# A change to a kernel

A Trainium2 kernel in raw Bass. Each change is traced through the code before it is run; then its result is given, and at the end why.

## The kernel

This version passes the check below. Parts that the changes do not touch are left out, as marked.

~~~python
import math
from contextlib import ExitStack
import numpy as np
import concourse.bass as bass
from concourse import mybir
ALU = mybir.AluOpType
ACT = mybir.ActivationFunctionType
AX = mybir.AxisListType
F32 = mybir.dt.float32
F32R = mybir.dt.float32r
U32 = mybir.dt.uint32
P = 128
D = 256
L = 256
KD = D // P
NT = L // P
# ... lines 17 to 24 left out
class Item:
    def __init__(self, turn, slot, per=2):
        self.turn, self.slot, self.per = turn, slot, per
        self.par = slot % 2
    @property
    def half(self):
        return self.turn * (self.per // 2) + self.slot // 2
    def ago(self, n):
        return Item(self.turn + (self.slot - n) // self.per, (self.slot - n) % self.per, self.per)
    def known(self):
        return isinstance(self.turn, int)
    def value(self):
        return self.per * self.turn + self.slot
    def before(self, n):
        return self.known() and self.value() < n
    def count(self, per, done):
        return self.turn * (self.per * per) + (self.slot * per + done)
# ... lines 42 to 50 left out
def run_steps(eng, n, stages, spare=0, per=2, peel=PEEL):
    last = max(lag for _, lag in stages)
    turns = (n - spare - peel) // per
    after = peel + turns * per
# ... lines 55 to 66 left out
def wait_apart(dve, spare, *waits):
    for semaphore, value in waits:
        dve.wait_ge(semaphore, value)
    dve.memset(spare, 0.0)
def split3(eng, out, lhs, rhs, start, stop):
    (lh, ll), (rh, rl) = lhs, rhs
    eng.matmul(out, lh, rh, start=start, stop=False)
    eng.matmul(out, lh, rl, start=False, stop=False)
    return eng.matmul(out, ll, rh, start=False, stop=stop)
def mixer_phase(nc, n_seq, signals, following, xT, x, x1, w_in, w_out, norm_w, conv_w, conv_b, A_log, D_param, dt_bias, masks):
    H, N_STATE, D_CONV, DI = 8, 64, 4, 512
    HD = DI // H
    MI = DI // P
    C_Z, C_X, C_BC, C_DT = 0, DI, 2 * DI, 2 * DI + 2 * N_STATE
    W_IN = C_DT + H
    RMS_EPS, LN_EPS = 1e-6, 1e-5
    with ExitStack() as ctx:
        def sb(name, shape, dt=F32):
            return ctx.enter_context(nc.sbuf_tensor("a_" + name, shape, dt))
        def sem(name):
            return signals.take("a_" + name)
        w_stage = sb("w_stage", [P, KD, W_IN])
        w_hi = sb("w_hi", [P, KD, C_DT], F32R)
        w_lo = sb("w_lo", [P, KD, C_DT], F32R)
        wo_stage = sb("wo_stage", [P, MI, D])
        wo_hi = sb("wo_hi", [P, MI, D], F32R)
        wo_lo = sb("wo_lo", [P, MI, D], F32R)
        nw = sb("nw", [P, MI])
        cw = sb("cw", [P, MI, D_CONV])
        cb = sb("cb", [P, MI])
        a_neg = sb("a_neg", [P, H])
        d_b = sb("d_b", [P, H])
        dtb = sb("dtb", [P, H])
        mk = sb("mk", [P, 3, P])
        upto, after, ident = mk[:, 0, :], mk[:, 1, :], mk[:, 2, :]
        spare = sb("spare", [P, 1])
        pow_half = sb("pow_half", [P, NT])
        rms_eps = sb("rms_eps", [P, NT])
        ln_eps = sb("ln_eps", [P, NT])
        xT_f = sb("xT_f", [P, 2, KD, L])
        xT_hi = sb("xT_hi", [P, 2, KD, L], F32R)
        xT_lo = sb("xT_lo", [P, 2, KD, L], F32R)
# ... lines 109 to 117 stand in the diff
        v_na = sb("v_na", [P, NT * H])
# ... lines 119 to 126 stand in the diff
        x_t = sb("x_t", [P, NT, DI])
        xd = sb("xd", [P, NT, DI])
        cx = sb("cx", [P, DI])
        rc = sb("rc", [P, 2 * H])
        t1 = sb("t1", [P, NT, DI])
        off_r = sb("off_r", [P, DI])
        t2 = sb("t2", [P, DI])
        y = sb("y", [P, 2, NT, DI])
        sq = sb("sq", [P, DI])
# ... lines 136 to 140 left out
        res = sb("res", [P, NT, D])
        st = sb("st", [P, NT, 6])
        mv = sb("mv", [P, NT, 2])
# ... lines 144 to 147 left out
        p23 = ctx.enter_context(nc.psum_tensor("a_p23", [P, 2, 512], F32))
        p45 = ctx.enter_context(nc.psum_tensor("a_p45", [P, 2, 512], F32))
        p6 = ctx.enter_context(nc.psum_tensor("a_p6", [P, 512], F32))
        p7 = ctx.enter_context(nc.psum_tensor("a_p7", [P, 512], F32))
        ps_xc = p01[:, :, :].rearrange("p b (m t) -> p (b m) t", m=2)
        ps_yT = p23[:, :, :].rearrange("p b (m t) -> p (b m) t", m=2)
        ps_bc = p6[:, 0:L]
        ps_out = p6[:, :].rearrange("p (c d) -> p c d", c=NT)
# ... lines 156 to 161 stand in the diff
        s_wout = sem("wout")
        s_whi_a = sem("whi_a")
        s_pow = sem("pow")
        s_xT_in = [sem("xT_in0"), sem("xT_in1")]
        s_x_in = [sem("x_in0"), sem("x_in1")]
# ... lines 167 to 177 stand in the diff
        W_PARTS = (slice(C_X, C_X + DI), slice(C_Z, C_Z + DI), slice(C_BC, C_DT))
        block = ctx.enter_context(nc.Block())
        @block.sync
        def _(sp):
            sp.dma_start(w_stage[:, :, :], w_in.rearrange("(k p) n -> p k n", p=P)).then_inc(s_w_in, 16)
            sp.dma_start(xT_f[:, 0, :, :], xT[:, :, 0:L]).then_inc(s_xT_in[0], 16)
            sp.dma_start(wo_stage[:, :, :], w_out.rearrange("(k p) n -> p k n", p=P)).then_inc(s_load, 16)
            sp.dma_start(nw[:, :], norm_w).then_inc(s_load, 16)
            sp.dma_start(cw[:, :, :], conv_w).then_inc(s_load, 16)
            sp.dma_start(cb[:, :], conv_b).then_inc(s_load, 16)
            sp.dma_start(a_neg[:, :], A_log.partition_broadcast(P)).then_inc(s_load, 16)
            sp.dma_start(d_b[:, :], D_param.partition_broadcast(P)).then_inc(s_load, 16)
            sp.dma_start(dtb[:, :], dt_bias.partition_broadcast(P)).then_inc(s_load, 16)
            sp.dma_start(mk[:, :, :], masks).then_inc(s_load, 16)
            def load_xT(b):
                if not b.before(2):
                    sp.wait_ge(s_xhi, b.ago(2).count(1, 1))
                    sp.wait_ge(s_xlo, b.ago(2).count(1, 1))
                    sp.wait_ge(s_small, b.ago(2).count(1, 1))
                sp.dma_start(xT_f[:, b.par, :, :], xT[:, :, bass.ds(b.value() * L, L)]).then_inc(s_xT_in[b.par], 16)
            def load_x(b):
                if not b.before(2):
                    sp.wait_ge(s_res, b.ago(2).count(NT, NT))
                sp.dma_start(x_f[:, b.par, :, :], x[bass.ds(b.value() * L, L), :].rearrange("(c p) d -> p c d", p=P)
                             ).then_inc(s_x_in[b.par], 16)
            def store(b):
                sp.wait_ge(s_x1, b.count(NT, NT))
                sp.dma_start(x1[bass.ds(b.value() * L, L), :].rearrange("(c p) d -> p c d", p=P), x1_t[:, b.par, :, :]
# ... lines 206 to 215 left out
        def _(pe):
            def pair(hi, lo, *at):
                return hi[at], lo[at]
            def in_x(b):
# ... lines 220 to 233 left out
            def in_z(b):
# ... lines 235 to 240 left out
                for c in range(NT):
                    for k in range(KD):
                        last = split3(pe, p45[:, c, :],
                                      pair(xT_hi, xT_lo, slice(None), b.par, k, slice(P * c, P * c + P)),
                                      pair(w_hi, w_lo, slice(None), k, slice(C_Z, C_Z + DI)), k == 0, k == KD - 1)
                last.then_inc(s_z, 1)
            def in_bc(b):
                if b.before(1):
                    pe.wait_ge(s_wprep, 3)
                if not b.before(3):
                    pe.wait_ge(s_res, b.ago(3).count(NT, NT))
                elif not b.before(1):
                    pe.wait_ge(s_bcc, b.ago(1).count(1, 1))
                for k in range(KD):
                    last = split3(pe, ps_bc, pair(w_hi, w_lo, slice(None), k, slice(C_BC, C_DT)),
# ... lines 256 to 293 stand in the diff
            def turn_x(b):
                pe.wait_ge(s_sx, b.count(1, 1))
                if b.known() and b.value() == n_seq - 1:
                    pe.wait_ge(s_xt, b.ago(1).count(1, 1))
                else:
                    pe.wait_ge(s_zs, b.ago(-1).count(1, 1))
                for c in range(NT):
                    for m in range(MI):
                        last = pe.transpose(p45[:, c, P * m:P * m + P], sx[:, b.par, m, P * c:P * c + P], ident)
                last.then_inc(s_T, 1)
# ... lines 304 to 319 left out
            def turn_y(b):
# ... lines 321 to 326 left out
            def out(b):
                if b.before(1):
                    pe.wait_ge(s_wout, MI + 2)
                pe.wait_ge(s_ylo, b.count(1, 1))
                if b.known() and b.value() >= n_seq - 2:
                    pe.wait_ge(s_res, b.ago(1).count(NT, NT))
                else:
                    pe.wait_ge(s_bcc, b.ago(-2).count(1, 1))
                for c in range(NT):
                    for m in range(MI):
                        last = split3(pe, ps_out[:, c, :], pair(yT_hi, yT_lo, slice(None), m, slice(P * c, P * c + P)),
# ... lines 338 to 352 stand in the diff
                    act.wait_ge(s_pow, 2)
                else:
                    act.wait_ge(s_conv, b.ago(1).count(12, 12))
                    act.wait_ge(s_sx, b.ago(1).count(1, 1))
                act.activation(xc_pad[:, :, D_CONV - 1:], ps_xc, ACT.Copy).then_inc(s_pad, 1)
                for m in range(MI):
                    last = act.activation(conv[:, m, :], ps_xc[:, m, :], ACT.Identity,
                                          bias=cb[:, m:m + 1], scale=cw[:, m, D_CONV - 1:D_CONV])
                last.then_inc(s_tap, 1)
            def squares(b):
                for c in range(NT):
                    act.wait_ge(s_y, b.count(NT, c + 1))
                    if c:
                        act.wait_ge(s_sq, b.count(NT, c))
                    elif not b.before(1):
                        act.wait_ge(s_sq, b.ago(1).count(NT, NT))
                    if not b.before(2) and c == 0:
# ... lines 370 to 380 stand in the diff
                    act.wait_ge(s_out, b.ago(1).count(1, 1))
                act.activation(yT_hi[:, :, :], ps_yT, ACT.Copy).then_inc(s_yhi, 1)
            def take_bc(b):
                act.wait_ge(s_bc, b.count(1, 1))
                if not b.before(2):
                    act.wait_ge(s_g, b.ago(2).count(1, 1))
                for w in range(2):
                    last = act.activation(bc[:, b.par, w, :], ps_bc[N_STATE * w:N_STATE * w + N_STATE, :], ACT.Copy)
                last.then_inc(s_bcc, 1)
            def exp_rc(b):
# ... lines 391 to 396 left out
            def exp_decay(c):
                def run(b):
                    act.wait_ge(s_E, b.count(NT, c + 1))
                    if not b.before(1):
                        act.wait_ge(s_mt, b.ago(1).count(NT, c + 1))
                    act.activation(e_x[:, c, :, :].rearrange("p h t -> p (h t)"),
                                   p23[:, :, :].rearrange("p b t -> p (b t)"), ACT.Exp).then_inc(s_exp, 1)
                return run
            def take_x(b):
                act.wait_ge(s_T, b.count(1, 1))
                if not b.before(1):
                    act.wait_ge(s_Y, b.ago(1).count(NT, NT))
# ... lines 409 to 419 stand in the diff
                act.wait_ge(s_dex, b.count(1, 1))
                if not b.before(1):
# ... lines 422 to 434 stand in the diff
                    dve.tensor_scalar(wo_stage[:, m, :], wo_stage[:, m, :], nw[:, m:m + 1], DI ** 0.5,
                                      ALU.mult, ALU.mult).then_inc(s_wout, 1)
                dve.wait_ge(s_wout, MI)
                dve.tensor_copy(wo_hi[:, :, :], wo_stage[:, :, :]).then_inc(s_wout, 1)
# ... lines 439 to 449 stand in the diff
                        dve.wait_ge(s_tap, b.count(1, 1))
                    for k in range(first, end):
                        for m in range(MI):
                            if k:
                                dve.wait_ge(s_conv, b.count(12, 4 * (k - 1) + m + 1))
                            dve.scalar_tensor_tensor(out=conv[:, m, :], in0=xc_pad[:, m, k:k + L],
# ... lines 456 to 467 stand in the diff
            def bias_dt(b):
                dve.wait_ge(s_small, b.count(1, 1))
                if not b.before(1):
                    dve.wait_ge(s_g, b.ago(1).count(1, 1))
                    dve.wait_ge(s_sp, b.ago(1).count(1, 1))
                dve.tensor_tensor(v_dt[:, :].rearrange("p (c h) -> p c h", c=NT),
                                  ps_dt.rearrange("p (c h) -> p c h", c=NT),
                                  dtb[:, :].unsqueeze(1).to_broadcast([P, NT, H]), ALU.add).then_inc(s_v, 1)
                dve.wait_ge(s_v, b.count(1, 1))
# ... lines 477 to 480 left out
            def mask_g(b):
                dve.wait_ge(s_g, b.count(1, 1))
                if not b.before(1):
                    dve.wait_ge(s_off, b.ago(1).count(1, 1))
                dve.tensor_copy(g_m[:, 1, :], ps_g[:, 1, :])
                dve.tensor_tensor(g_m[:, 0:3:2, :], ps_g[:, 0:3:2, :], upto.unsqueeze(1).to_broadcast([P, 2, P]),
                                  ALU.mult).then_inc(s_gm, 1)
            def weigh(c):
                def run(b):
                    dve.wait_ge(s_exp, b.count(NT, c + 1))
# ... lines 491 to 517 stand in the diff
                dve.wait_ge(s_x_in[b.par], b.half * 16 + 16)
                if not b.before(1):
                    dve.wait_ge(s_x1, b.ago(1).count(NT, NT))
                for c in range(NT):
                    dve.scalar_tensor_tensor(out=res[:, c, :], in0=ps_out[:, c, :], scalar=rinv[:, b.par, c:c + 1],
                                             in1=x_f[:, b.par, c, :], op0=ALU.mult, op1=ALU.add).then_inc(s_res, 1)
                for c in range(NT):
                    dve.wait_ge(s_res, b.count(NT, c + 1))
                    dve.bn_stats(st[:, c, :], res[:, c, :]).then_inc(s_st, 1)
# ... lines 527 to 537 left out
            def add_d(b):
                dve.wait_ge(s_xd, b.count(1, 1))
                for c in range(NT):
                    dve.wait_ge(s_Y, b.count(NT, c + 1))
                    if not b.before(1):
                        dve.wait_ge(s_y, b.ago(1).count(NT, NT))
                    dve.tensor_tensor(t1[:, c, :], p01[:, c, :], xd[:, c, :], ALU.add).then_inc(s_t1, 1)
                dve.wait_ge(s_off, b.count(1, 1))
                dve.wait_ge(s_rc, b.count(1, 1))
                if not b.before(1):
                    dve.wait_ge(s_t2, b.ago(1).count(1, 1))
# ... lines 549 to 572 stand in the diff
                pool.wait_ge(s_xhi, b.count(1, 1))
                if not b.before(2):
                    pool.wait_ge(s_bc, b.ago(2).count(1, 1))
                pool.tensor_tensor(xT_lo[:, b.par, :, :], xT_f[:, b.par, :, :], xT_hi[:, b.par, :, :].bitcast(F32),
                                   ALU.subtract).then_inc(s_xlo, 1)
            def scale_x(b):
                pool.wait_ge(s_xt, b.count(1, 1))
                pool.wait_ge(s_rc, b.count(1, 1))
                if not b.before(1):
                    pool.wait_ge(s_off, b.ago(1).count(1, 1))
                pool.tensor_tensor(cx[:, :].rearrange("p (h d) -> p h d", h=H),
                                   x_t[:, 0, :].rearrange("p (h d) -> p h d", h=H),
                                   rc[:, H:2 * H].unsqueeze(2).to_broadcast([P, H, HD]), ALU.mult).then_inc(s_cx, 1)
                if not b.before(1):
                    pool.wait_ge(s_t1, b.ago(1).count(NT, NT))
                for c in range(NT):
                    last = pool.tensor_tensor(xd[:, c, :].rearrange("p (h d) -> p h d", h=H),
# ... lines 590 to 604 stand in the diff
                    pool.wait_ge(s_yT, b.ago(2).count(1, 1))
                    pool.wait_ge(s_sq, b.ago(2).count(NT, NT))
                pool.wait_ge(s_zs, b.count(1, 1))
                pool.tensor_tensor(y[:, b.par, 0, :], t1[:, 0, :], zs[:, b.par, 0, :], ALU.mult).then_inc(s_y, 1)
                pool.wait_ge(s_or, b.count(1, 1))
                if not b.before(1):
                    pool.wait_ge(s_y, b.ago(1).count(NT, NT))
                pool.tensor_tensor(t2[:, :], t1[:, 1, :], off_r[:, :], ALU.add).then_inc(s_t2, 1)
                pool.wait_ge(s_t2, b.count(1, 1))
                pool.tensor_tensor(y[:, b.par, 1, :], t2[:, :], zs[:, b.par, 1, :], ALU.mult).then_inc(s_y, 1)
            def inv_rms(b):
# ... lines 616 to 623 left out
            def inv_std(b):
                pool.wait_ge(s_mv, b.count(NT, NT))
                if not b.before(1):
                    pool.wait_ge(s_rs, b.ago(1).count(1, 1))
                pool.tensor_tensor(ve[:, :], mv[:, :, 1], ln_eps[:, :], ALU.add).then_inc(s_ve, 1)
                pool.wait_ge(s_ve, b.count(1, 1))
                if not b.before(1):
                    pool.wait_ge(s_x1, b.ago(1).count(NT, NT))
                pool.tensor_tensor(rstd[:, :], ve[:, :], pow_half[:, 0:NT], ALU.pow).then_inc(s_rs, 1)
            pool.wait_ge(s_load, 16 * N_LOADS)
            pool.wait_ge(s_pow, 4)
            x_low(Item(0, 0))
            def x_low_next(b):
# ... lines 637 to 643 stand in the diff
        self.item, self.v, self.par = item, v, v % 2
    def ago(self, n):
        back = -((self.v - n) // self.PER)
        return Unit(self.item.ago(back), (self.v - n) % self.PER)
    def before(self, n):
        return self.item.known() and self.item.value() * self.PER + self.v < n
    def count(self, per, done):
        return self.item.count(self.PER * per, self.v * per + done)
def by_unit(stages, ahead, after):
# ... lines 653 to 662 left out
class Routing:
    def __init__(self, nc, ctx, n_seq, gate_w, w_parts, slots, lanes):
        def sb(name, shape, dt=F32):
            return ctx.enter_context(nc.sbuf_tensor("r_" + name, shape, dt))
# ... lines 667 to 670 left out
        rows = E * self.region + (E - 1) * L
# ... lines 672 to 679 left out
class AttentionWeights:
# ... lines 681 to 683 left out
    def __init__(self, nc, ctx, signals, wq, bq, wk, bk, wv, bv, wo, bo, masks):
        def sb(name, shape):
            return ctx.enter_context(nc.sbuf_tensor("b_" + name, shape, F32))
# ... lines 687 to 696 left out
        self.rows = self.w_stage[:, 0:2, :].rearrange("p i n -> p (i n)").rearrange("p (e r d) -> p e r d", e=E, r=2)
    def load(self, sp):
        wq, bq, wk, bk, wv, bv, wo, bo, masks = self.sources
# ... lines 700 to 708 left out
class Projections:
    LK, HD, DH = 77, 64, 1024
    MH = DH // P
    def __init__(self, nc, ctx):
        def sb(name, shape, dt=F32):
            return ctx.enter_context(nc.sbuf_tensor("b_" + name, shape, dt))
# ... lines 715 to 720 left out
def keys_values_phase(nc, n_seq, signals, done_with, ctxT, weights, proj, w2, routing, keys, values):
    LK, HD, DH, MH = proj.LK, proj.HD, proj.DH, proj.MH
# ... lines 723 to 728 left out
    with ExitStack() as ctx:
        def sb(name, shape, dt=F32):
            return ctx.enter_context(nc.sbuf_tensor("k_" + name, shape, dt))
        def sem(name):
            return signals.take("k_" + name)
# ... lines 734 to 750 left out
        s_k, s_v, s_kc, s_vc, s_chi, s_clo, s_khi, s_klo, s_vhi, s_vlo, s_ohi, s_ready = (
# ... lines 752 to 875 left out
def attention_phase(nc, n_seq, signals, x1, keys, values, x2, weights, proj, w2, rows_in, routing):
    LK, HD, DH, MH = proj.LK, proj.HD, proj.DH, proj.MH
# ... lines 878 to 881 left out
    with ExitStack() as ctx:
        def sb(name, shape, dt=F32):
            return ctx.enter_context(nc.sbuf_tensor("b_" + name, shape, dt))
        def sem(name):
            return signals.take("b_" + name)
        wq_hi, wq_lo, wo_hi, wo_lo, bq_s, kz = proj.wq_hi, proj.wq_lo, proj.wo_hi, proj.wo_lo, proj.bq_s, proj.kz
        bo_b, ident = weights.bo_b, weights.mk[:, 2, :]
        spare = sb("spare", [P, 1])
# ... lines 890 to 893 left out
        xT_hi = sb("xT_hi", [P, 2, KD, L], F32R)
# ... lines 895 to 907 left out
        res = sb("res", [P, NT, D])
        st = sb("st", [P, NT, 6])
        mv = sb("mv", [P, NT, 2])
# ... lines 911 to 914 left out
        before = sb("before", [P, P], BF16)
# ... lines 916 to 963 left out
        s_x, s_q, s_s, s_pT, s_oT, s_out, s_x2T, s_g, s_rank = (
            sem(n) for n in ("x", "q", "s", "pT", "oT", "out", "x2T", "g", "rank"))
        s_xhi, s_qc, s_exp, s_pTc, s_ohi, s_x2c = (sem(n) for n in ("xhi", "qc", "exp", "pTc", "ohi", "x2c"))
        s_xlo, s_mx, s_sum, s_rec, s_pn, s_olo, s_res, s_st, s_mv, s_x2 = (
            sem(n) for n in ("xlo", "mx", "sum", "rec", "pn", "olo", "res", "st", "mv", "x2"))
        s_xrb, s_ve, s_rs = (sem(n) for n in ("xrb", "ve", "rs"))
# ... lines 970 to 987 left out
        def _(sp):
            def rows(a, b):
# ... lines 990 to 1000 left out
            def load_keys(b):
                if not b.before(2):
                    sp.wait_ge(s_s, b.ago(2).count(4, 4))
                for a in range(2):
                    half = slice(HD * a, HD * a + HD)
# ... lines 1006 to 1034 left out
            run_steps(sp, n_seq, [(load_keys, 0), (load_xa_ahead, 0), (load_values, 0), (load_later, 0), (load_part, 0), (store, 3),
                                  (store_part, 1)],
                      spare=2, peel=8)
# ... lines 1038 to 1047 left out
        def _(pe):
            def turn_x(b):
# ... lines 1050 to 1072 left out
            def scores(u):
# ... lines 1074 to 1132 left out
            def gate(b):
                if b.before(1):
                    pe.wait_ge(s_const, 16 * 3)
                pe.wait_ge(s_x2c, b.count(1, 1))
                for j in range(NT):
                    for k in range(KD):
                        last = pe.matmul(ps_g[:, E * j:E * j + E], x2T[:, j, k, :], gw[:, k, :],
                                         start=(k == 0), stop=(k == KD - 1))
                last.then_inc(s_g, 1)
# ... lines 1142 to 1155 left out
        def _(act):
            def x_high(b):
                act.wait_ge(s_x, b.count(1, 1))
                if not b.before(2):
                    act.wait_ge(s_q, b.ago(2).count(4, 4))
                act.activation(xT_hi[:, b.par, :, :].rearrange("p k t -> p (k t)"), ps_x[:, :], ACT.Copy
                               ).then_inc(s_xhi, 1)
# ... lines 1163 to 1200 left out
        def _(dve):
# ... lines 1202 to 1234 left out
            def residual(b):
# ... lines 1236 to 1376 left out
        def _(pool):
# ... lines 1378 to 1388 left out
            def inv_std(b):
# ... lines 1390 to 1456 left out
def experts_phase(nc, signals, done_with, routing, b1, weights, w2):
    LN_E = 1e-6
    T = L
    n_tiles = routing.n_tiles
    X = 4
    with ExitStack() as ctx:
        def sb(name, shape, dt=F32):
            return ctx.enter_context(nc.sbuf_tensor("c_" + name, shape, dt))
        def sem(name):
            return signals.take("c_" + name)
        ident, rows_b = weights.mk[:, 2, :], weights.rows
        w1 = sb("w1", [P, 2, MF, 2, D], F32R)
        b1_c = sb("b1_c", [P, 2, MF])
        spare = sb("spare", [P, 1])
        pow_half = sb("pow_half", [P, NT])
        xa = sb("xa", [P, X, NT, WIDE])
        xT_hi = sb("xT_hi", [P, 2, KD, T], F32R)
# ... lines 1474 to 1479 left out
        st = sb("st", [P, NT, 6])
        mv = sb("mv", [P, 2, NT, 2])
# ... lines 1482 to 1497 left out
        s_xhi, s_gelu, s_hhi, s_os = (sem(n) for n in ("xhi", "gelu", "hhi", "os"))
        s_xlo, s_hlo, s_y, s_st, s_mv, s_t = (sem(n) for n in ("xlo", "hlo", "y", "st", "mv", "t"))
        s_xb, s_ve, s_rs, s_rw, s_held, s_to, s_part, s_share, s_move = (
# ... lines 1501 to 1541 left out
        def _(pe):
            def turn_x(t):
# ... lines 1544 to 1582 left out
        def _(act):
            def x_high(t):
                act.wait_ge(s_x, t.count(1, 1))
                if not t.before(2):
                    act.wait_ge(s_h, t.ago(2).count(1, 1))
                act.activation(xT_hi[:, t.par, :, :].rearrange("p k t -> p (k t)"), ps_x[t.par][:, :], ACT.Copy
                               ).then_inc(s_xhi, 1)
            def x_high_next(t):
                if not (t.known() and t.value() + 1 >= n_tiles):
                    x_high(t.ago(-1))
# ... lines 1593 to 1608 left out
            def scale_out(t):
# ... lines 1610 to 1613 left out
                for c in range(NT):
                    last = act.activation(o_s[:, t.par, c, :], tt[:, t.par, c, :], ACT.Copy,
                                          scale=rw[:, t.par, c:c + 1])
# ... lines 1617 to 1620 left out
        def _(dve):
# ... lines 1622 to 1629 left out
            def x_low_next(t):
# ... lines 1631 to 1684 left out
        def _(pool):
# ... lines 1686 to 1694 left out
            def scale(t):
# ... lines 1696 to 1717 left out
def finish_phase(nc, n_seq, signals, routing, x2, rows, masks, out):
    LN_EPS = 1e-5
    with ExitStack() as ctx:
        def sb(name, shape, dt=F32):
            return ctx.enter_context(nc.sbuf_tensor("d_" + name, shape, dt))
        def sem(name):
            return signals.take("d_" + name)
        X = 4
        ident = sb("ident", [P, P])
# ... lines 1727 to 1734 left out
        spare = sb("spare", [P, 1])
        st = sb("st", [P, NT, 6])
        mv = sb("mv", [P, 2, NT, 2])
# ... lines 1738 to 1747 left out
        s_w, s_wT, s_b, s_y, s_st, s_mv, s_rs, s_nm, s_ot = (
# ... lines 1749 to 1841 left out
        def _(pool):
            pool.wait_ge(s_one, 2)
            def join(b):
# ... lines 1845 to 1849 left out
            def inv_std(b):
# ... lines 1851 to 1859 left out
def program(nc, n_seq, xT, x, ctxT, a_w_in, a_w_out, a_norm_w, a_conv_w, a_conv_b, a_A_log, a_D_param, a_dt_bias,
            b_wq, b_bq, b_wk, b_bk, b_wv, b_bv, b_wo, b_bo, c_gate_w, c_w, c_b1, c_rows, masks, slots, lanes, out):
    x1 = nc.dram_tensor("x1_scratch", [n_seq * L, D], F32).ap()
# ... lines 1863 to 1923 left out
~~~

## The check

Each version is built for the chip and then run in the instruction-level simulator with its race detector on. The run must end, and the outputs must be finite and agree with the reference within bounds. A version can fail by a data race, a semaphore race, a deadlock, NaN or inf, wrong values, a read of memory that it has not written, or a refusal by the build. The simulator fills memory that was never written with NaN and refuses most reads of bytes that still belong to an earlier tile.

## Change 1, to the kernel above

~~~diff
--- before.py
+++ after.py
@@ -109,9 +109,7 @@
         x_f = sb("x_f", [P, 2, NT, D])
         xc_pad = sb("xc_pad", [P, MI, L + D_CONV - 1])
         conv = sb("conv", [P, MI, L])
-        conv_t = sb("conv_t", [P, MI, L])
         sx = sb("sx", [P, 2, MI, L])
-        z_t = sb("z_t", [P, NT, DI])
         zs = sb("zs", [P, 2, NT, DI])
         bc = sb("bc", [N_STATE, 2, 2, L])
         v_dt = sb("v_dt", [P, NT * H])
@@ -119,8 +117,18 @@
         v_ex = sb("v_ex", [P, NT * H])
         v_ln = sb("v_ln", [P, NT * H])
         v_sp = sb("v_sp", [P, NT * H])
-        l_dt = sb("l_dt", [P, 2, NT * H])
-        lm = sb("lm", [P, NT, H, P])
+        a_rep = sb("a_rep", [P, NT * H])
+        l_dt = sb("l_dt", [P, 2, 4, NT * H])
+        cum_hi = sb("cum_hi", [4 * NT * H, P], F32R)
+        cum = sb("cum", [4 * NT * H, P], F32R)
+        to_t = sb("to_t", [4 * NT * H, H, P], F32R)
+        to_s = sb("to_s", [4 * NT * H, NT, P], F32R)
+        of_head = sb("of_head", [4 * NT * H, H])
+        of_block = sb("of_block", [4 * NT * H, NT])
+        of_part = sb("of_part", [4 * NT * H, 2])
+        sign = sb("sign", [4 * NT * H, 1])
+        to_t_sel = sb("to_t_sel", [4 * NT * H, H])
+        to_s_sel = sb("to_s_sel", [4 * NT * H, NT])
         g_m = sb("g_m", [P, 3, P])
         e_x = sb("e_x", [P, NT, H, P])
         mt = sb("mt", [P, NT, H, P])
@@ -156,6 +164,7 @@
         ps_g = p7[:, 0:3 * P].rearrange("p (g t) -> p g t", g=3)
         ps_dt = p7[:, 3 * P:3 * P + NT * H]
         ps_rc = p7[:, 3 * P + NT * H:3 * P + NT * H + 2 * H]
+        ps_cum = p7[0:4 * NT * H, 0:P]
         s_load = sem("load")
         s_w_in = sem("w_in")
         s_wprep = sem("wprep")
@@ -167,11 +176,12 @@
         s_x1_out = [sem("x1_out0"), sem("x1_out1")]
         s_xc, s_z, s_yT, s_bc, s_small, s_g, s_E, s_T, s_out, s_Y, s_off = (
             sem(n) for n in ("xc", "z", "yT", "bc", "small", "g", "E", "T", "out", "Y", "off"))
-        s_pad, s_tap, s_sq, s_yhi, s_zt, s_bcc, s_rc, s_exp, s_xt, s_ct, s_dex, s_dln = (
-            sem(n) for n in ("pad", "tap", "sq", "yhi", "zt", "bcc", "rc", "exp", "xt", "ct", "dex", "dln"))
-        s_xhi, s_conv, s_ylo, s_zs, s_v, s_na, s_gm, s_mt, s_sx, s_sp, s_l, s_res, s_st, s_mv, s_x1, s_t1, s_or = (
-            sem(n) for n in ("xhi", "conv", "ylo", "zs", "v", "na", "gm", "mt", "sx", "sp", "l", "res", "st",
-                             "mv", "x1", "t1", "or"))
+        s_cum = sem("cum")
+        s_pad, s_tap, s_sq, s_yhi, s_zs, s_bcc, s_rc, s_exp, s_xt, s_sx, s_dex, s_dln, s_xhi, s_chi = (
+            sem(n) for n in ("pad", "tap", "sq", "yhi", "zs", "bcc", "rc", "exp", "xt", "sx", "dex", "dln", "xhi", "chi"))
+        s_conv, s_ylo, s_v, s_na, s_gm, s_mt, s_sp, s_l, s_res, s_st, s_mv, s_x1, s_t1, s_or, s_sel, s_wn, s_to_s = (
+            sem(n) for n in ("conv", "ylo", "v", "na", "gm", "mt", "sp", "l", "res", "st", "mv", "x1", "t1", "or",
+                             "sel", "wn", "to_s"))
         s_xlo, s_cx, s_xd, s_lm, s_t2, s_y, s_ri, s_ve, s_rs = (
             sem(n) for n in ("xlo", "cx", "xd", "lm", "t2", "y", "ri", "ve", "rs"))
         N_LOADS = 8
@@ -256,38 +266,41 @@
                                   pair(xT_hi, xT_lo, slice(None), b.par, k), k == 0, k == KD - 1)
                 last.then_inc(s_bc, 1)
             def step_size(b):
-                if not b.before(2):
-                    pe.wait_ge(s_or, b.ago(2).count(1, 1))
-                elif b.value() == 1:
-                    pe.wait_ge(s_v, 1)
+                if not b.before(1):
+                    pe.wait_ge(s_wn, b.ago(1).count(1, 1))
                 for c in range(NT):
                     for k in range(KD):
                         last = pe.matmul(ps_dt[:, H * c:H * c + H], xT_f[:, b.par, k, P * c:P * c + P],
                                          w_stage[:, k, C_DT:W_IN], start=(k == 0), stop=(k == KD - 1))
                 last.then_inc(s_small, 1)
             def scores(b):
-                if b.before(1):
-                    pe.wait_ge(s_load, 16 * N_LOADS)
-                if b.known() and b.value() == n_seq - 1:
-                    pe.wait_ge(s_or, b.ago(1).count(1, 1))
+                pe.wait_ge(s_wn, b.count(1, 1))
                 pe.wait_ge(s_bcc, b.count(1, 1))
-                pe.wait_ge(s_l, b.count(1, 1))
                 bT, cT = bc[:, b.par, 0, :], bc[:, b.par, 1, :]
                 pe.matmul(ps_g[:, 0:2, :].rearrange("p g t -> p (g t)"), bT[:, 0:P], cT, start=True, stop=True)
                 pe.matmul(ps_g[:, 2, :], bT[:, P:L], cT[:, P:L], start=True, stop=True)
-                pe.matmul(ps_rc[:, 0:H], upto, l_dt[:, b.par, H:2 * H], start=True, stop=True)
-                pe.matmul(ps_rc[:, H:2 * H], after, l_dt[:, b.par, 0:H], start=True, stop=True).then_inc(s_g, 1)
+                pe.matmul(ps_rc[:, 0:H], upto, l_dt[:, b.par, 0, H:2 * H], start=True, stop=True)
+                pe.matmul(ps_rc[:, H:2 * H], after, l_dt[:, b.par, 0, 0:H], start=True, stop=True).then_inc(s_g, 1)
+            def cumulate(b):
+                if b.before(1):
+                    pe.wait_ge(s_load, 16 * N_LOADS)
+                pe.wait_ge(s_l, b.count(1, 1))
+                if not b.before(1):
+                    pe.wait_ge(s_or, b.ago(1).count(1, 1))
+                pe.matmul(ps_cum, l_dt[:, b.par, :, :].rearrange("p r n -> p (r n)"), upto, start=True, stop=True
+                          ).then_inc(s_cum, 1)
             def decay(c):
                 def run(b):
                     if c == 0:
                         pe.wait_ge(s_lm, b.count(1, 1))
+                        pe.wait_ge(s_to_s, b.count(1, 1))
                         if not b.before(1):
                             pe.wait_ge(s_ylo, b.ago(1).count(1, 1))
                     else:
                         pe.wait_ge(s_exp, b.count(NT, 1))
                     for j in range(2):
-                        last = pe.matmul(p23[:, j, :], after,
-                                         lm[:, c, 4 * j:4 * j + 4, :].rearrange("p h t -> p (h t)"),
+                        last = pe.matmul(p23[:, j, :], to_s[:, c, :],
+                                         to_t[:, 4 * j:4 * j + 4, :].rearrange("p h t -> p (h t)"),
                                          start=True, stop=True)
                     last.then_inc(s_E, 1)
                 return run
@@ -338,15 +351,20 @@
                                       pair(wo_hi, wo_lo, slice(None), m), m == 0, m == MI - 1)
                 last.then_inc(s_out, 1)
             run_steps(pe, n_seq, [
-                (in_x, 0), (turn_y, 2), (in_z, 0), (in_bc, 0), (step_size, 0), (scores, 1), (decay(0), 1), (turn_x, 1),
+                (in_x, 0), (turn_y, 2), (cumulate, 1), (in_z, 0), (in_bc, 0), (step_size, 0), (scores, 1), (decay(0), 1), (turn_x, 1),
                 (decay(1), 1), (out, 2), (mix, 1), (mix_off, 1)])
         @block.scalar
         def _(act):
+            act.wait_ge(s_xT_in[0], 16)
+            act.activation(xT_hi[:, 0, :, :], xT_f[:, 0, :, :], ACT.Copy).then_inc(s_xhi, 1)
             act.wait_ge(s_w_in, 16)
             for part in W_PARTS:
                 act.activation(w_hi[:, :, part], w_stage[:, :, part], ACT.Copy).then_inc(s_whi_a, 1)
             act.wait_ge(s_load, 16 * N_LOADS)
             act.activation(a_neg[:, :], a_neg[:, :], ACT.Exp).then_inc(s_whi_a, 1)
+            def x_high_next(b):
+                if not (b.known() and b.value() + 1 >= n_seq):
+                    x_high(b.ago(-1))
             def take_xc(b):
                 act.wait_ge(s_xc, b.count(1, 1))
                 if b.before(1):
@@ -370,11 +388,11 @@
                         act.wait_ge(s_ri, b.ago(2).count(2, 1))
                     act.activation(sq[:, :], y[:, b.par, c, :], ACT.Square, accum_out=ss[:, b.par, c:c + 1]
                                    ).then_inc(s_sq, 1)
-            def tanh_z(b):
+            def silu_z(b):
                 act.wait_ge(s_z, b.count(1, 1))
-                if not b.before(1):
-                    act.wait_ge(s_zs, b.ago(1).count(1, 1))
-                act.activation(z_t[:, :, :], p45[:, :, :], ACT.Tanh, scale=0.5).then_inc(s_zt, 1)
+                if not b.before(2):
+                    act.wait_ge(s_y, b.ago(2).count(NT, NT))
+                act.activation(zs[:, b.par, :, :], p45[:, :, :], ACT.Silu).then_inc(s_zs, 1)
             def y_high(b):
                 act.wait_ge(s_yT, b.count(1, 1))
                 if not b.before(1):
@@ -409,11 +427,21 @@
                     act.wait_ge(s_xd, b.ago(1).count(1, 1))
                     act.wait_ge(s_cx, b.ago(1).count(1, 1))
                 act.activation(x_t[:, :, :], p45[:, :, :], ACT.Copy).then_inc(s_xt, 1)
-            def tanh_conv(b):
+            def silu_conv(b):
                 act.wait_ge(s_conv, b.count(12, 12))
-                if not b.before(1):
-                    act.wait_ge(s_sx, b.ago(1).count(1, 1))
-                act.activation(conv_t[:, :, :], conv[:, :, :], ACT.Tanh, scale=0.5).then_inc(s_ct, 1)
+                if not b.before(2):
+                    act.wait_ge(s_T, b.ago(2).count(1, 1))
+                act.activation(sx[:, b.par, :, :], conv[:, :, :], ACT.Silu).then_inc(s_sx, 1)
+            def x_high(b):
+                act.wait_ge(s_xT_in[b.par], b.half * 16 + 16)
+                if not b.before(2):
+                    act.wait_ge(s_bc, b.ago(2).count(1, 1))
+                act.activation(xT_hi[:, b.par, :, :], xT_f[:, b.par, :, :], ACT.Copy).then_inc(s_xhi, 1)
+            def cum_high(b):
+                act.wait_ge(s_cum, b.count(1, 1))
+                if not b.before(1):
+                    act.wait_ge(s_wn, b.ago(1).count(1, 1))
+                act.activation(cum_hi[:, :], ps_cum, ACT.Copy).then_inc(s_chi, 1)
             def softplus(b):
                 act.wait_ge(s_na, b.count(1, 1))
                 act.activation(v_ex[:, :], v_na[:, :], ACT.Exp).then_inc(s_dex, 1)
@@ -422,13 +450,13 @@
                     act.wait_ge(s_sp, b.ago(1).count(1, 1))
                 act.activation(v_ln[:, :], v_ex[:, :], ACT.Ln, bias=1.0).then_inc(s_dln, 1)
             run_steps(act, n_seq, [
-                (take_xc, 0), (squares, 2), (y_high, 2), (tanh_z, 0), (take_bc, 0), (exp_decay(0), 1), (exp_rc, 1),
-                (take_x, 1), (exp_decay(1), 1), (tanh_conv, 0), (softplus, 0)])
+                (take_xc, 0), (y_high, 2), (cum_high, 1), (silu_z, 0), (x_high_next, 0), (take_bc, 0), (squares, 2), (exp_decay(0), 1), (exp_rc, 1),
+                (take_x, 1), (exp_decay(1), 1), (silu_conv, 0), (softplus, 0)])
         @block.vector
         def _(dve):
             dve.memset(xc_pad[:, :, :], 0.0).then_inc(s_pow, 1)
             dve.memset(pow_half[:, :], -0.5).then_inc(s_pow, 1)
-            dve.memset(rms_eps[:, :], 16 * DI * RMS_EPS).then_inc(s_pow, 1)
+            dve.memset(rms_eps[:, :], DI * RMS_EPS).then_inc(s_pow, 1)
             dve.memset(ln_eps[:, :], LN_EPS).then_inc(s_pow, 1)
             def prep_out():
                 for m in range(MI):
@@ -439,11 +467,6 @@
                 dve.wait_ge(s_wout, MI + 1)
                 dve.tensor_tensor(wo_lo[:, :, :], wo_stage[:, :, :], wo_hi[:, :, :].bitcast(F32), ALU.subtract
                                   ).then_inc(s_wout, 1)
-            def x_high(b):
-                dve.wait_ge(s_xT_in[b.par], b.half * 16 + 16)
-                if not b.before(2):
-                    dve.wait_ge(s_bc, b.ago(2).count(1, 1))
-                dve.tensor_copy(xT_hi[:, b.par, :, :], xT_f[:, b.par, :, :]).then_inc(s_xhi, 1)
             def taps(first, end):
                 def run(b):
                     if first == 0:
@@ -456,12 +479,6 @@
                                                      scalar=cw[:, m, k:k + 1], in1=conv[:, m, :],
                                                      op0=ALU.mult, op1=ALU.add).then_inc(s_conv, 1)
                 return run
-            def gate(b):
-                dve.wait_ge(s_zt, b.count(1, 1))
-                if not b.before(2):
-                    dve.wait_ge(s_y, b.ago(2).count(NT, NT))
-                dve.scalar_tensor_tensor(out=zs[:, b.par, :, :], in0=z_t[:, :, :], scalar=1.0, in1=p45[:, :, :],
-                                         op0=ALU.add, op1=ALU.mult).then_inc(s_zs, 1)
             def y_low(b):
                 dve.wait_ge(s_yhi, b.count(1, 1))
                 dve.tensor_tensor(yT_lo[:, :, :], ps_yT, yT_hi[:, :, :].bitcast(F32), ALU.subtract).then_inc(s_ylo, 1)
@@ -491,27 +508,37 @@
                     dve.wait_ge(s_gm, b.count(1, 1))
                     if not b.before(1):
                         dve.wait_ge(s_Y, b.ago(1).count(NT, c + 1))
-                    dve.tensor_tensor(mt[:, c, :, :], e_x[:, c, :, :],
-                                      g_m[:, 2 * c, :].unsqueeze(1).to_broadcast([P, H, P]), ALU.mult
-                                      ).then_inc(s_mt, 1)
+                    dve.scalar_tensor_tensor(out=mt[:, c, :, :], in0=e_x[:, c, :, :], scalar=1.0,
+                                             in1=g_m[:, 2 * c, :].unsqueeze(1).to_broadcast([P, H, P]),
+                                             op0=ALU.min, op1=ALU.mult).then_inc(s_mt, 1)
                 return run
-            def silu_conv(b):
-                dve.wait_ge(s_ct, b.count(1, 1))
-                if not b.before(2):
-                    dve.wait_ge(s_T, b.ago(2).count(1, 1))
-                dve.scalar_tensor_tensor(out=sx[:, b.par, :, :], in0=conv_t[:, :, :], scalar=1.0, in1=conv[:, :, :],
-                                         op0=ALU.add, op1=ALU.mult).then_inc(s_sx, 1)
             def log_decay(b):
                 dve.wait_ge(s_dln, b.count(1, 1))
                 dve.scalar_tensor_tensor(out=v_sp[:, :], in0=v_dt[:, :], scalar=0.0, in1=v_ln[:, :],
                                          op0=ALU.max, op1=ALU.add).then_inc(s_sp, 1)
                 dve.wait_ge(s_sp, b.count(1, 1))
                 if not b.before(2):
-                    dve.wait_ge(s_lm, b.ago(2).count(1, 1))
                     dve.wait_ge(s_g, b.ago(2).count(1, 1))
-                dve.tensor_tensor(l_dt[:, b.par, :].rearrange("p (c h) -> p c h", c=NT),
-                                  v_sp[:, :].rearrange("p (c h) -> p c h", c=NT),
-                                  a_neg[:, :].unsqueeze(1).to_broadcast([P, NT, H]), ALU.mult).then_inc(s_l, 1)
+                dve.tensor_tensor(l_dt[:, b.par, :, :], v_sp[:, :].unsqueeze(1).to_broadcast([P, 4, NT * H]),
+                                  a_rep[:, :].unsqueeze(1).to_broadcast([P, 4, NT * H]), ALU.mult).then_inc(s_l, 1)
+            def cum_parts(b):
+                dve.wait_ge(s_chi, b.count(1, 1))
+                if b.before(1):
+                    dve.wait_ge(s_sel, 3)
+                else:
+                    dve.wait_ge(s_lm, b.ago(1).count(1, 1))
+                    dve.wait_ge(s_to_s, b.ago(1).count(1, 1))
+                dve.scalar_tensor_tensor(out=cum[:, :], in0=ps_cum, scalar=of_part[:, 1:2],
+                                         in1=cum_hi[:, :].bitcast(F32), op0=ALU.mult, op1=ALU.subtract
+                                         ).then_inc(s_wn, 1)
+                dve.wait_ge(s_wn, b.count(1, 1))
+                if b.before(1):
+                    dve.wait_ge(s_sel, 8)
+                else:
+                    dve.wait_ge(s_E, b.ago(1).count(NT, NT))
+                dve.tensor_tensor(to_s[32:64, :, :], cum[32:64, :].bitcast(F32).unsqueeze(1).to_broadcast([32, NT, P]),
+                                  to_s_sel[32:64, :].unsqueeze(2).to_broadcast([32, NT, P]), ALU.mult
+                                  ).then_inc(s_to_s, 1)
             def residual(b):
                 dve.wait_ge(s_out, b.count(1, 1))
                 dve.wait_ge(s_ri, b.count(2, 2))
@@ -549,24 +576,41 @@
                 dve.tensor_tensor(off_r[:, :].rearrange("p (h d) -> p h d", h=H),
                                   p7[:, :].rearrange("p (h d) -> p h d", h=H),
                                   rc[:, 0:H].unsqueeze(2).to_broadcast([P, H, HD]), ALU.mult).then_inc(s_or, 1)
-            x_high(Item(0, 0))
             for i, part in enumerate(W_PARTS):
                 dve.wait_ge(s_whi_a, i + 1)
                 dve.tensor_tensor(w_lo[:, :, part], w_stage[:, :, part], w_hi[:, :, part].bitcast(F32), ALU.subtract
                                   ).then_inc(s_wprep, 1)
-            def x_high_next(b):
-                if not (b.known() and b.value() + 1 >= n_seq):
-                    x_high(b.ago(-1))
+            def prep_decay():
+                rows = ident[0:4 * NT * H, 0:4 * NT * H]
+                dve.tensor_reduce(of_head[:, :], rows.rearrange("p (j h) -> p h j", h=H), AX.X, ALU.add
+                                  ).then_inc(s_sel, 1)
+                dve.tensor_reduce(of_block[:, :], rows.rearrange("p (g c h) -> p c g h", c=NT, h=H), AX.XY, ALU.add
+                                  ).then_inc(s_sel, 1)
+                dve.tensor_reduce(of_part[:, :], rows.rearrange("p (u w f) -> p w u f", u=2, w=2), AX.XY, ALU.add
+                                  ).then_inc(s_sel, 1)
+                dve.wait_ge(s_sel, 3)
+                dve.tensor_scalar(sign[:, :], of_part[:, 1:2], 2.0, -1.0, ALU.mult, ALU.add).then_inc(s_sel, 1)
+                dve.tensor_copy(to_s[0:32, :, :], of_block[0:32, :].unsqueeze(2).to_broadcast([32, NT, P])
+                                ).then_inc(s_sel, 1)
+                dve.tensor_copy(to_t[32:64, :, :], of_head[32:64, :].unsqueeze(2).to_broadcast([32, H, P])
+                                ).then_inc(s_sel, 1)
+                dve.wait_ge(s_sel, 6)
+                dve.tensor_scalar(to_t_sel[:, :], of_head[:, :], sign[:, 0:1], None, ALU.mult).then_inc(s_sel, 1)
+                dve.tensor_scalar(to_s_sel[:, :], of_block[:, :], sign[:, 0:1], -1.0, ALU.mult, ALU.mult
+                                  ).then_inc(s_sel, 1)
             def prep_once(b):
                 if b.before(1):
                     dve.wait_ge(s_load, 16 * N_LOADS)
                     dve.wait_ge(s_whi_a, len(W_PARTS) + 1)
-                    dve.tensor_scalar(a_neg[:, :], a_neg[:, :], -1.0, None, ALU.mult).then_inc(s_wprep, 1)
+                    dve.tensor_scalar(a_rep[:, :].rearrange("p (c h) -> p c h", c=NT),
+                                      a_neg[:, :].unsqueeze(1).to_broadcast([P, NT, H]), -1.0, None, ALU.mult
+                                      ).then_inc(s_wprep, 1)
+                    prep_decay()
                     prep_out()
             run_steps(dve, n_seq, [
-                (prep_once, 0), (x_high_next, 0), (taps(0, 1), 0), (y_low, 2), (gate, 0), (bias_dt, 0), (mask_g, 1),
+                (prep_once, 0), (taps(0, 1), 0), (cum_parts, 1), (y_low, 2), (bias_dt, 0), (mask_g, 1),
                 (taps(1, 2), 0), (weigh(0), 1), (weigh(1), 1), (taps(2, 3), 0), (normalise, 3), (add_d, 1),
-                (silu_conv, 0), (log_decay, 0), (residual, 2)], spare=2)
+                (log_decay, 0), (residual, 2)], spare=2)
         @block.gpsimd
         def _(pool):
             def x_low(b):
@@ -590,15 +634,19 @@
                                               x_t[:, c, :].rearrange("p (h d) -> p h d", h=H),
                                               d_b[:, :].unsqueeze(2).to_broadcast([P, H, HD]), ALU.mult)
                 last.then_inc(s_xd, 1)
-            def spread_l(b):
-                pool.wait_ge(s_l, b.count(1, 1))
-                if not b.before(1):
+            def spread_cum(b):
+                pool.wait_ge(s_wn, b.count(1, 1))
+                if b.before(1):
+                    pool.wait_ge(s_sel, 8)
+                else:
                     pool.wait_ge(s_E, b.ago(1).count(NT, NT))
-                for c in range(NT):
-                    last = pool.tensor_tensor(lm[:, c, :, :],
-                                              l_dt[:, b.par, H * c:H * c + H].unsqueeze(2).to_broadcast([P, H, P]),
-                                              upto.unsqueeze(1).to_broadcast([P, H, P]), ALU.mult)
-                last.then_inc(s_lm, 1)
+                if b.known() and b.value() >= n_seq - 2:
+                    pool.wait_ge(s_rs, b.ago(2).count(1, 1))
+                else:
+                    pool.wait_ge(s_xlo, b.ago(-2).count(1, 1))
+                pool.tensor_tensor(to_t[0:32, :, :], cum[0:32, :].bitcast(F32).unsqueeze(1).to_broadcast([32, H, P]),
+                                   to_t_sel[0:32, :].unsqueeze(2).to_broadcast([32, H, P]), ALU.mult).then_inc(s_lm, 1)
+                pool.wait_ge(s_lm, b.count(1, 1))
             def join(b):
                 pool.wait_ge(s_t1, b.count(NT, 1))
                 if not b.before(2):
@@ -637,7 +685,7 @@
                 if not (b.known() and b.value() + 1 >= n_seq):
                     x_low(b.ago(-1))
             run_steps(pool, n_seq, [
-                (x_low_next, 0), (inv_rms, 2), (scale_x, 1), (join, 1), (spread_l, 0), (inv_std, 2)], spare=2)
+                (x_low_next, 0), (spread_cum, 1), (inv_rms, 2), (scale_x, 1), (join, 1), (inv_std, 2)], spare=2)
 class Unit:
     PER = 4
     def __init__(self, item, v):
~~~

### Trace

1. Hunks in order.
 - SBUF: `conv_t`, `z_t` and `lm` go. `a_rep`, a four-replica `l_dt`, and 64-row `cum_hi`, `cum`, `to_t`, `to_s` plus selectors come in.
 - PSUM: `ps_cum` is added at p7, partitions 0-63, columns 0-127.
 - Semaphores: `s_zt`, `s_ct` go; `s_cum`, `s_chi`, `s_sel`, `s_wn`, `s_to_s` come.
 - PE: `step_size` and `scores` get new waits, `cumulate` is new, `decay` has new operands.
 - ACT: it takes `x_high`, `silu_z`, `silu_conv`, `cum_high`; `squares` moves later.
 - DVE: `rms_eps` changes; `x_high`, `gate`, `silu_conv` go; `weigh` clamps; `log_decay` writes four copies; `cum_parts` and `prep_decay` are new.
 - Pool: `spread_l` becomes `spread_cum`, at lag 1.

2. Space. Removed per partition: 4 KiB + 4 KiB + 8 KiB. Added: `to_t` 4 KiB, `to_s` 1 KiB, `cum` and `cum_hi` 0.5 KiB each, `l_dt` +384 bytes, and small selectors. The phase shrinks. Semaphores grow by three; `signals.take` is in left-out lines.

3. Algebra of the decay. The 64 rows are (r, c, h) with r = 0..3. `ps_cum` = l_dt^T · upto, so row (r,c,h) holds the inclusive sum of l up to t. `of_part` sums ident over u and f (16 wide), so column 1 is 1 for r = 1, 3.
 `cum = ps_cum*of_part[1] - cum_hi` gives -hi on even r and the remainder lo on odd r. `sign` is -1 on even r and +1 on odd r.
 `to_t[0:32]` = cum·of_head·sign, hence +hi and +lo. `to_s[32:64]` = cum·of_block·(-sign), hence -hi and -lo. The other halves hold the indicators.
 The product over rows, for block c and head h, is cum_t - cum_s. The old form, l·upto under `after`, summed s < k <= t, which is the same for s <= t.

4. Does s > t do harm? There the exponent is positive and Exp may become large, even inf. `op0=ALU.min` with scalar 1.0 acts before the multiply by `g_m`, and `g_m[:, 0:3:2]` was multiplied by `upto`, so the result is 1·0 = 0, with no inf·0. Input sizes are not shown; a finite check on intermediates would be the only way for this to fail.

5. Scaling. (1+tanh(v/2))·v is twice silu, so the old x and z paths made y four times larger, and the square 16 times larger. `rms_eps` falls from `16 * DI * RMS_EPS` to `DI * RMS_EPS`, which matches. B and C do not come from `conv`, and the D term is linear in x. The values agree.

6. `prep_decay` counts. Three reductions give `s_sel` 3; sign gives 4; two copies give 6; two selectors give 8. Waits at 3, 6 and 8 match. Shapes: `(j h)` is 8×8, `(g c h)` is 4×2×8, `(u w f)` is 2×2×16; outputs are [64,8], [64,2], [64,2]. ident arrives before `wait_ge(s_load, 16 * N_LOADS)` passes. All of `to_s` and `to_t` is therefore written before the first `decay`: rows 32-63 of `to_t` and 0-31 of `to_s` before 8, the rest by `s_lm` and `s_to_s`. `a_rep` is written before `prep_decay`, and its first reader, `log_decay(0)`, follows on the same engine after many later completions have been awaited.

7. Bank p7, item b, step b+1. `cumulate(b)` waits `s_l(b)`, so `bias_dt(b)` has read ps_dt, and `s_or(b-1)`, so the last read of the previous p7 contents is over. ACT reads after `s_cum`; DVE reads after `s_chi`. `step_size(b+1)` waits `s_wn(b)`, so PE returns to the bank only after both. On the last item no step_size runs, but `scores` itself waits `s_wn(b)`. `bias_dt(b+1)` waits `s_g(b)`, so it does not meet `scores(b)`.
 Does the start flag of `scores(b)` destroy ps_dt(b+1)? The Trainium skill (PSUM) says first_mm clears bits and not data over its bank, and both k accumulations have ended by then. `mix_off`'s waits are left out and unchanged; step_size(b+1) already preceded it in program order.

8. Reuse of the new buffers.
 - `cum_hi`: `cum_high(b)` waits `s_wn(b-1)`, after DVE's read.
 - `cum`: waits `s_lm(b-1)` and `s_to_s(b-1)`, both readers.
 - `to_s` and `to_t`: both writers wait `s_E(b-1)` at NT, after both decays.
 - `l_dt` slot: the removed `s_lm` wait covered pool's read, which no longer exists. `s_g(b-2)` covers `scores`, and `cumulate(b-2)` is behind it through `s_wn`.

9. Waits removed with `gate` and the DVE `silu_conv`. `zs` is now written under `s_y(b-2)`, as before. `turn_x(b)` waits `s_zs(b+1)`, which now marks ACT's p45 read, the only one. `sx` waits `s_T(b-2)`; `take_xc` waits `s_sx(b-1)` before overwriting `conv`. `xT_hi` waits `s_bc(b-2)`, the last PE reader.

10. Deadlock, step 1. PE runs cumulate(0) (needs l(0) from step 0), in_z(1), in_bc(1), step_size(1) (needs wn(0)). ACT runs take_xc(1), cum_high(0), silu_z(1), x_high(2), which needs bc(0) and load 2. Load 2 needs xhi(0), xlo(0), small(0). DVE runs taps0(1), cum_parts(0). Pool runs x_low(2), which needs xhi(2), then spread_cum(0) with `s_xlo(2)`, just made. No circle.

11. Middle step s. ACT's y_high(s-2) needs turn_y(s-2), which stands before cumulate on PE, and join(s-2), from pool's previous step. cum_high(s-1) follows, then DVE's cum_parts(s-1) with `s_lm(s-2)`, `s_E(s-2)` from step s-1, then y_low(s-2). decay0(s-1) needs `s_ylo(s-2)`, made in the same DVE step before anything that depends on decay. squares(s-2) now stands after take_bc(s); `in_bc(s)` depends on `s_res(s-3)` from the previous step, so inv_rms(s-2), out and residual still follow.

12. Last steps. spread_cum for b = n_seq-2 would ask for `s_xlo` of item n_seq, which never exists; the branch `b.value() >= n_seq - 2` instead waits `s_rs(b-2)`, made by inv_std one step earlier. Pool runs with `spare=2`, so looped items at lag 1 stay below n_seq-2.

13. Operand rules. `decay` contracts 64 rows of F32R on both sides, written as F32R by DVE and pool. `cum_parts` has one PSUM tensor, `ps_cum`. Its second instruction has both inputs starting at partition 32, so the different-quadrant hang that the Trainium skill (VectorE) describes does not arise. Pool touches only SBUF.

14. Weighing: no count, slot or bank is left unordered. The riskiest new access is `ps_cum` over p7, closed by `s_or(b-1)` before and `pe.wait_ge(s_wn, ...)` after. What remains is Exp overflow before the clamp, and the hidden waits of `mix_off`. The forecast is that it passes.

Verdict before the run: it passes the check (chance of passing: 77 in 100).

### Result

The version produced NaN or inf.

~~~text
NonfiniteError: dt.float32@a_p23_set:[[1024, 128], [1, 1024]]_acted has 5581 nonfinite elements, 4.257965087890625%
~~~

## Trying a fix

Step 4 found it: `a_p23` with `_acted` is `exp_decay`'s Exp over 128 × 1024 decay sums, and 5581 are nonfinite because `min` comes later. The bound must precede Exp; adding -1e6 where s > t within PE's accumulation needs no new handshake.

~~~diff
--- before.py
+++ after.py
@@ -128,4 +128,6 @@
         of_part = sb("of_part", [4 * NT * H, 2])
         sign = sb("sign", [4 * NT * H, 1])
+        diag = sb("diag", [P, P], F32R)
+        bar = sb("bar", [P, 4, P], F32R)
         to_t_sel = sb("to_t_sel", [4 * NT * H, H])
         to_s_sel = sb("to_s_sel", [4 * NT * H, NT])
@@ -300,7 +302,9 @@
                         pe.wait_ge(s_exp, b.count(NT, 1))
                     for j in range(2):
-                        last = pe.matmul(p23[:, j, :], to_s[:, c, :],
-                                         to_t[:, 4 * j:4 * j + 4, :].rearrange("p h t -> p (h t)"),
-                                         start=True, stop=True)
+                        pe.matmul(p23[:, j, :], to_s[:, c, :],
+                                  to_t[:, 4 * j:4 * j + 4, :].rearrange("p h t -> p (h t)"),
+                                  start=True, stop=False)
+                        last = pe.matmul(p23[:, j, :], diag[:, :], bar[:, :, :].rearrange("p h t -> p (h t)"),
+                                         start=False, stop=True)
                     last.then_inc(s_E, 1)
                 return run
@@ -534,5 +538,5 @@
                 dve.wait_ge(s_wn, b.count(1, 1))
                 if b.before(1):
-                    dve.wait_ge(s_sel, 8)
+                    dve.wait_ge(s_sel, 10)
                 else:
                     dve.wait_ge(s_E, b.ago(1).count(NT, NT))
@@ -599,4 +603,7 @@
                 dve.tensor_scalar(to_s_sel[:, :], of_block[:, :], sign[:, 0:1], -1.0, ALU.mult, ALU.mult
                                   ).then_inc(s_sel, 1)
+                dve.tensor_copy(diag[:, :], ident).then_inc(s_sel, 1)
+                dve.tensor_scalar(bar[:, :, :], after.unsqueeze(1).to_broadcast([P, 4, P]), -1.0e6, None, ALU.mult
+                                  ).then_inc(s_sel, 1)
             def prep_once(b):
                 if b.before(1):
@@ -638,5 +645,5 @@
                 pool.wait_ge(s_wn, b.count(1, 1))
                 if b.before(1):
-                    pool.wait_ge(s_sel, 8)
+                    pool.wait_ge(s_sel, 10)
                 else:
                     pool.wait_ge(s_E, b.ago(1).count(NT, NT))
~~~

`diag` times `bar` adds -1e6 exactly where `after` is 1, thus s > t, and zero elsewhere, so Exp gives 0 there and keeps the wanted sums. `s_sel` now ends at 10, and both final waits ask for 10; `s_lm` and `s_to_s` carry that to PE. The 2.5 KiB added per partition fits within the space the change freed. A later fault may have been hidden; passing is likelier than not. Chance of passing: 80 in 100.

The patched version deadlocked.

~~~text
DeadlockException: Deadlock detected!
simulate(): machine quiescent with 13 timeline(s) still parked — deadlock:
  The program has branches, so an instruction said to be still to come may never run.
  Core 0: ACT is stuck at I-1401 (EventSemaphore, just before kernel.py:443): a_xT_in0 (Sem110) is 256 and must be >= 272. Everything found on this core that adds to it has run; SP I-134 (DMACopy, kernel.py:209) is the last in program order.
  Core 0: SP is stuck at I-188 (DMACopy, kernel.py:217): a_x1 (Sem153) is 56 and must be >= 58. DVE I-2159 (TensorScalarPtr, kernel.py:567) would add 1, but comes 9 instructions after I-2143, where DVE is stuck; 7 more instructions would add to it.
[cut]
~~~

### A second try, on top of the first

The first fault is gone; a second one that it hid now shows. ACT asks for `a_xT_in0` >= 272 before line 443, which the count `b.half * 16 + 16` places in `x_high`: half 16, slot 0, hence item 32. Its 256 are the 16 loads of items 0, 2, ..., 30, and SP has no more. `x_high_next` stops at n_seq only where `b.known()`. On DVE it ran under `spare=2`; change 1 moved it to ACT, whose `run_steps` has no spare, so step 31 is a looped item and requests item 32. ACT then never reaches `exp_decay(0)` of item 30, DVE likely waits there, and `normalise` of item 28, which gives `a_x1` 57 and 58, never runs for SP. The message is cut. ACT needs the last two steps unrolled, as DVE and pool have them.

~~~diff
--- before.py
+++ after.py
@@ -456,5 +456,5 @@
             run_steps(act, n_seq, [
                 (take_xc, 0), (y_high, 2), (cum_high, 1), (silu_z, 0), (x_high_next, 0), (take_bc, 0), (squares, 2), (exp_decay(0), 1), (exp_rc, 1),
-                (take_x, 1), (exp_decay(1), 1), (silu_conv, 0), (softplus, 0)])
+                (take_x, 1), (exp_decay(1), 1), (silu_conv, 0), (softplus, 0)], spare=2)
         @block.vector
         def _(dve):
~~~

With `spare=2` the last two lag-0 items of ACT are known, so `x_high_next` returns at item 31 and no wait for item 32 remains. DVE and pool already split their steps so. Every count stays as it was, since the same stages run for the same items. No SBUF space or semaphore is added. The run reached step 31 of 32 without a race report, which leaves mainly the tail and the final comparison of values open. Chance of passing: 88 in 100.

The patched version passed the check.

The pass confirms both causes: nothing nonfinite, and no wait for item 32. The patched version was not run on a chip. It cures both faults and keeps the change, at the price of four extra matmuls per item and 2.5 KiB per partition. `spare=2` adds no wait. "the same stages run for the same items" is not exact: `x_high` no longer runs for item 32. "DVE likely waits there" remains a guess. That step 31 was looped on ACT rests on the body of `run_steps`, the value of `PEEL` and `n_seq`, which are not printed; the message and the pass bear it out.

## Why change 1 failed

The deciding rule is the check's own: a version fails by "NaN or inf", and it is applied at the activation, not only to the outputs. In the first kernel `lm` was `l_dt` times `upto`, contracted with `after`; for s >= t that sum is empty, so Exp gave 1.

The second fault has this rule: `x_high_next` asks for the next item, and its end test stops it only where `b.known()` holds, so on its engine the step of the last item has to stand outside the loop. Before the change DVE's `spare=2` ensured that.

On a chip, by the code, an inf becomes 1 under `min` and then 0 under the mask, so only the checker objects; what a chip's Exp returns there is not run. The wait for a load that is never issued is in the program itself.

The trace in hindsight. Step 4 reached the place and let it go: "a finite check on intermediates would be the only way for this to fail". It followed the value to the product in `weigh` and treated a clean product as enough. Step 14 repeated "Exp overflow before the clamp" as a remainder and still forecast a pass.

Input sizes are not printed, but the new `op0=ALU.min` with `scalar=1.0` showed that values above 1 were expected from Exp. Step 3 restricted its equivalence to "the same for s <= t" without weighing the other half of the block.

The second fault was missed. Step 1 recorded that ACT takes `x_high`, and step 12 checked the last steps with "Pool runs with `spare=2`", but did not ask the same of ACT, whose `run_steps` had no `spare`. Steps 10 and 11 tested step 1 and a middle step, where the load that ACT asks for exists. Step 14's list of what remains, Exp overflow and the hidden waits of `mix_off`, is therefore incomplete.

The recounted numbers in steps 2 and 6 hold: 384 bytes for `l_dt`, three more semaphores, and `s_sel` at 3, 6 and 8.

To carry over. When a masked sum is replaced by a difference of cumulative sums, evaluate the exponent on the masked side too, and ask whether Exp itself stays finite before any later clamp or mask, since this check objects to inf on the way. When a stage that looks one item ahead moves to another engine, check that the `spare` which makes its end test work moves with it.
